# A change to a kernel

A Trainium2 kernel in raw Bass. Each change is traced through the code before it is run; then its result is given, and at the end why.

## The inputs

From the reference program:

~~~python
kernel_name = 'mk_sandwich_d1_jaxref_r8_1535c7'
~~~

The reference program's inputs, by name, type and shape:

~~~text
L0_attn_x: float32 [4, 512, 256]
L0_attn_q_project: float32 [2048, 256]
L0_attn_k_project: float32 [512, 256]
L0_attn_v_project: float32 [512, 256]
L0_attn_q_bias: float32 [2048]
L0_attn_k_bias: float32 [512]
L0_attn_v_bias: float32 [512]
L0_attn_o_project: float32 [256, 2048]
L0_attn_ln_weight: float32 [256]
L0_ffn_ln1_w: float32 [256]
L0_ffn_wq: float32 [256, 2048]
L0_ffn_wk: float32 [256, 512]
L0_ffn_wv: float32 [256, 512]
L0_ffn_wo: float32 [2048, 256]
L0_ffn_ln2_w: float32 [256]
L0_ffn_gate_w: float32 [256, 8]
L0_ffn_w1: float32 [8, 256, 1024]
L0_ffn_w2: float32 [8, 1024, 256]
L0_ffn_w3: float32 [8, 256, 1024]
~~~

## The kernel

This version passes the check below. Parts that the changes do not touch are left out, as marked.

~~~python
from contextlib import ExitStack
import concourse.bass as bass
from concourse import mybir
F32 = mybir.dt.float32
F32R = mybir.dt.float32r
BF16 = mybir.dt.bfloat16
I32 = mybir.dt.int32
U32 = mybir.dt.uint32
ALU = mybir.AluOpType
ACT = mybir.ActivationFunctionType
AX_X = mybir.AxisListType.X
P = 128
B, S, H = 4, 512, 256
T = B * S
TILES = T // P
KT = H // P
QT = S // P
G = 4
QROWS = 512
QTILES = QROWS // P
WROWS = QROWS + 2 * P
PROJ = WROWS // P
T_K, T_V = QTILES, QTILES + 1
STEPS = B * G
D1, D2 = 128, 64
E, F = 8, 1024
FT = F // P
TOPK = 2
SLOTS = 256
BLOCKS = (TOPK * T + E * (SLOTS - 1)) // SLOTS
SA = SLOTS // P
LN_EPS = 1e-5
RMS_A_EPS = 1e-6
RMS_B_EPS = 1e-5
MASKED = -1e30
Q_ORDER = (0, 1, 3, 2)
LAG = 6
VALUES_LAG = 2
N_SCORE = 4
N_PROB = 8
N_TURN = 2
DOWN_LAG = 3
N_UP = 4
SPLIT_LAG = 4
N_GATED = 4
def program(nc, x_in, cos_in, sin_in, wa_in, ba_in, oa_in,
            wb_in, ob_in, ln_in, gate_in, w1_in, w2_in, w3_in, out):
    with ExitStack() as ctx:
        def sb(name, shape, dt=F32, stack=ctx):
            return stack.enter_context(nc.sbuf_tensor(name, shape, dt))
        def sem(name):
            return ctx.enter_context(nc.semaphore(name))
        bank = [ctx.enter_context(nc.psum_tensor(f"bank{i}", [P, 512], F32)) for i in range(8)]
        score_bank, turn_bank, o_bank, x_bank = bank[0:4], bank[4:6], bank[6], bank[7]
        up_bank, down_bank, router_bank, slot_bank = bank[0:4], bank[4:6], bank[6], bank[7]
        slot_rows = nc.dram_tensor("slot_rows", (BLOCKS * SLOTS, H), F32).ap()
        slot_results = nc.dram_tensor("slot_results", (BLOCKS * SLOTS, H), F32).ap()
        x = sb("x", [P, TILES, H])
        acc = sb("acc", [P, TILES, H])
        second_keys = ExitStack()
        k_hi = sb("k_hi", [P, 2, 2, S], F32R, stack=second_keys)
        k_lo = sb("k_lo", [P, 2, 2, S], F32R, stack=second_keys)
        second_keys.close()
        first_keys = ExitStack()
# ... lines 65 to 106 left out
        wo_lo = sb("wo_lo", [P, QTILES, H], F32R, stack=both)
        projected = sb("projected", [P, 2, S], stack=both)
        vT = sb("vT", [P, S], stack=both)
        v = sb("v", [P, 2, QT, P], stack=both)
# ... lines 111 to 175 left out
        scattered = sem("scattered")
        weights_loaded = [sem("weights_even_loaded"), sem("weights_odd_loaded")]
        block_loaded = [sem("block_even_loaded"), sem("block_odd_loaded")]
        block_turned = sem("block_turned")
        block_high_ready = sem("block_high_ready")
        block_T_ready = sem("block_T_ready")
        w13_high_ready = sem("w13_high_ready")
        w13_ready = sem("w13_ready")
        w2_high_ready = sem("w2_high_ready")
        w2_ready = sem("w2_ready")
        product_ready = sem("product_ready")
        gated_high_ready = sem("gated_high_ready")
        up_ready = sem("up_ready")
        relu_ready = sem("relu_ready")
        gated_ready = sem("gated_ready")
        down_done = sem("down_done")
        result_ready = sem("result_ready")
        result_stored = [sem("result_even_stored"), sem("result_odd_stored")]
        gathered = [sem(f"gathered{b}") for b in range(B)]
        stored = sem("stored")
        out_ready = sem("out_ready")
        def attention_sems(tag):
            names = ["w_loaded", "w_high_ready", "w_ready", "wo_loaded", "wo_high_ready", "wo_ready",
                     "oT_high_ready", "proj_psum_ready", "x_bank_empty", "cos_ready", "sin_ready",
                     "high_ready", "q_ready", "k_ready", "v_psum_ready", "scores_ready", "max_ready", "probs_ready",
                     "rinv_ready", "norm_ready", "pt_psum_ready", "pt_ready", "o_psum_ready", "o_bank_empty",
                     "y_psum_ready"]
            return {n: sem(f"{n}_{tag}") for n in names}
        class Phase:
            def __init__(self, number, head, w_dram, o_dram, slots):
                self.number = number
                self.first = number == 0
                self.sems = attention_sems("ab"[number])
                self.units = QROWS // head * QT
                self.group = self.units // QTILES
                self.w_dram, self.o_dram = w_dram, o_dram
                self.slots = {u: list(ev) for u, ev in slots.items()}
                for j in range(QTILES):
                    u = (j + 1) * self.group - 1 + LAG + VALUES_LAG
                    self.slots.setdefault(u % self.units, []).append(("values", j, -(u // self.units)))
            def events(self, u, kind):
                return [e for e in self.slots.get(u, []) if kinds[kind](e)]
            def values_before(self, u, back):
                slot, d = (u - back, 0) if u >= back else (self.units + u - back, -1)
                return [(e[1], e[2] + d) for e in self.slots.get(slot, []) if e[0] == "values"]
            def before(self, of, event, kind):
                n = 0
                for u in range(self.units):
                    for e in self.slots.get(u, []):
                        if e == event:
                            return n
                        n += kinds[kind](e) and e[2] in of
                raise ValueError(event)
            def per_step(self, of, kind):
                return sum(kinds[kind](e) and e[2] in of for ev in self.slots.values() for e in ev)
            def number_of(self, s, event, kind):
                start = PROLOGUE[kind]
                if isinstance(s, int) and s == 0:
                    return start + self.before((0, 1), event, kind)
                if isinstance(s, int) and s == STEPS - 1:
                    of = (-1, 0)
                elif isinstance(s, int) and s == STEPS:
                    of = (-1,)
                else:
                    of = (-1, 0, 1)
                full = self.per_step((-1, 0, 1), kind)
                start += self.per_step((0, 1), kind)
                if isinstance(s, int) and s == STEPS:
                    return (start + full * (STEPS - 2) + self.per_step((-1, 0), kind)
                            + self.before(of, event, kind))
                return full * (s - 1) + start + self.before(of, event, kind)
            def parity_of(self, s, parity, event):
                return self.number_of(s if isinstance(s, int) else 2 - parity, event, "rotate") % 2
            def two_before(self, s, event):
                row = [e for u in sorted(self.slots) for e in self.events(u, "rotate")]
                n = row.index(event)
                _, t, d = row[n - 2]
                d -= n < 2
                return ("k_ready", s + d + 1) if t == T_K else ("q_ready", QTILES * (s + d) + t + 1)
        kinds = {
            "x": lambda e: e[0] in ("project", "output"),
# ... lines 257 to 260 left out
        FIRST_TILES = (T_K, 0, 1, 2)
        PROLOGUE = {"x": 4, "o": 0, "project": 4, "rotate": 4}
        phases = [
            Phase(0, D1, wa_in, oa_in, {
                0: [("project", 3, 0)], 1: [("split_o", 0, -1)], 2: [("project", T_V, 0)],
                3: [("split_o", 1, -1)], 4: [("split_o", 2, -1)], 6: [("turn_v", 0, 0), ("split_o", 3, -1)],
                5: [("project", T_K, 1)], 7: [("project", 0, 1)], 9: [("project", 1, 1)],
                10: [("output", 0, -1)], 12: [("output", 1, -1)], 14: [("project", 2, 1)]}),
            Phase(1, D2, wb_in, ob_in, {
                0: [("project", 3, 0)], 2: [("project", T_V, 0)], 3: [("split_o", 0, -1)],
                5: [("turn_v", 0, 0), ("split_o", 1, -1)], 6: [("split_o", 2, -1)], 7: [("split_o", 3, -1)],
                9: [("project", T_K, 1)], 11: [("output", 0, -1)], 14: [("output", 1, -1)],
                17: [("project", 0, 1)], 21: [("project", 1, 1)], 26: [("project", 2, 1)]}),
        ]
        PROBS0, PTPSUM0, PT0, OPSUM0 = N_SCORE, N_PROB, N_TURN, 2
        PRODUCT0, DOWN0, RESULT0 = N_UP, FT, 2
        def steps(eng, slot, ph):
            def step(s, parity, of, upto=ph.units):
                for u in range(upto):
                    slot(s, parity, u, of)
            step(0, 0, (0, 1))
            with eng.Fori(0, (STEPS - 2) // 2) as pair:
                step(2 * pair + 1, 1, (-1, 0, 1))
                step(2 * pair + 2, 0, (-1, 0, 1))
            step(STEPS - 1, 1, (-1, 0))
            step(STEPS, 0, (-1,), max(u for u, ev in ph.slots.items() if any(e[2] == -1 for e in ev)) + 1)
        def unit_at(ph, s, u, back, of):
            if u >= back:
                return (s, u - back) if 0 in of else None
            return (s - 1, ph.units + u - back) if -1 in of else None
        block = ctx.enter_context(nc.Block())
        @block.sync
        def _(sp):
# ... lines 294 to 300 left out
            def load_w(ph, s):
                sp.dma_start(w_qkv[:, :, :], ph.w_dram[bass.ds((s % G) * H, H), :]
                             .rearrange("(k p) n -> p k n", p=P)).then_inc(ph.sems["w_loaded"], 16)
            def load_wo(ph, s):
                sp.dma_start(w_o[:, :, :], ph.o_dram[bass.ds((s % G) * QROWS, QROWS), :]
                             .rearrange("(k p) n -> p k n", p=P)).then_inc(ph.sems["wo_loaded"], 16)
            def load_expert(j, par):
                e = sp.value_load(block_expert[0:1, bass.ds(j, 1)], min_val=0, max_val=E - 1)
                for dst, src, rows in ((w13[par][:, 0, :, :], w1_in, H), (w13[par][:, 1, :, :], w3_in, H),
                                       (w2[par][:, :, :], w2_in, F)):
                    sp.dma_start(dst, src[bass.ds(e * rows, rows), :].rearrange("(k p) n -> p k n", p=P))\
                        .then_inc(weights_loaded[par], 16)
            def load_block(j, par):
                sp.dma_start(slot_tok[:, par, :, :], slot_rows[bass.ds(j * SLOTS, SLOTS), :]
                             .rearrange("(a p) h -> p a h", p=P)).then_inc(block_loaded[par], 16)
            def store_result(j, par):
                sp.wait_ge(result_ready, RESULT0 + j + 1)
                sp.dma_start(slot_results[bass.ds(j * SLOTS, SLOTS), :].rearrange("(a p) h -> p a h", p=P),
                             result[:, par, :, :]).then_inc(result_stored[par], 16)
            rows = slot_rows.rearrange("(p r) h -> p (r h)", p=P)
            width = rows.shape[1]
            sp.wait_ge(acc_cleared, 3)
            pieces = list(range(0, width, TILES * H))
            for at in pieces:
                n = min(TILES * H, width - at)
                sp.dma_start(rows[:, at:at + n], acc[:, :, :].rearrange("p i h -> p (i h)")[:, 0:n])\
                    .then_inc(rows_cleared, 16)
            for ph in phases:
                c = ph.sems
                load_w(ph, 0)
# ... lines 331 to 340 left out
                load_wo(ph, STEPS - 1)
                sp.wait_ge(c["x_bank_empty"], ph.number_of(STEPS, ("output", 1, -1), "x") + 1)
            sp.wait_ge(experts_ready, 1)
            load_expert(0, 0)
# ... lines 345 to 348 left out
            def next_block(j, par):
                sp.wait_ge(w13_ready, FT * (j - 1))
                sp.wait_ge(w2_ready, FT * (j - 1))
                load_expert(j, par)
                sp.wait_ge(block_turned, j - 1)
                load_block(j, par)
                store_result(j - 2, par)
# ... lines 356 to 365 left out
        def _(pool):
# ... lines 367 to 374 left out
                .then_inc(consts_ready, 1)
            pool.iota(block_start_i[:, :, :], pattern=[[SLOTS, BLOCKS], [0, E]], base=0, channel_multiplier=0)\
                .then_inc(consts_ready, 1)
            pool.memset(acc[:, :, :], 0.0).then_inc(acc_cleared, 1)
            pool.memset(ones[:, :], 1.0).then_inc(acc_cleared, 1)
            pool.wait_ge(consts_ready, 4)
            pool.tensor_copy(identity_b[:, :], identity[:, :]).then_inc(small_ready, 1)
            pool.tensor_copy(causal_b[:, :], causal[:, :]).then_inc(small_ready, 1)
            pool.tensor_copy(iota_e[:, :, :], iota_i[:, :, :]).then_inc(small_ready, 1)
            pool.tensor_copy(block_start[:, :, :], block_start_i[:, :, :]).then_inc(small_ready, 1)
            pool.memset(ones_b[:, :], 1.0).then_inc(small_ready, 1)
            pool.wait_ge(small_ready, 5)
            pool.affine_select(out=earlier_b[:, :], in_=ones_b[:, :], compare_op=ALU.is_gt, fill=0.0,
                               base=0, pattern=[[1, P]], channel_multiplier=-1).then_inc(small_ready, 1)
            pool.wait_ge(acc_cleared, 4)
            pool.wait_ge(tables_loaded, 5 * 16)
            def attention(ph):
                c = ph.sems
                def take_projected(sp_, t, parity, i, x_number, number):
                    pool.wait_ge(c["x_bank_empty"], x_number + 1)
                    if ph.first:
                        pool.tensor_tensor(times_cos[:, i, :], projected[:, i, :], cosT[:, :], ALU.mult)\
                            .then_inc(c["cos_ready"], 1)
                        return
                    high_seen = number + 1
                    if t < T_K:
                        if not (isinstance(sp_, int) and sp_ == 0):
                            pool.wait_ge(c["scores_ready"], (sp_ - 1) * ph.units + (t + 1) * ph.group)
                        halves = (slice(0, D2), slice(D2, P))
                        for n in range(2):
                            part = projected[halves[n], i, :]
                            ins = pool.tensor_tensor(q_hl[halves[n], 2 * t + n, :], part,
                                                     ones[halves[n], 0:1].broadcast_to([D2, S]), ALU.mult)
                        ins.then_inc(c["high_ready"], 1)
                        pool.wait_ge(c["high_ready"], high_seen)
                        for n in range(2):
                            ins = pool.tensor_tensor(q_hl[halves[1 - n], 2 * t + n, :], projected[halves[n], i, :],
                                                     q_hl[halves[n], 2 * t + n, :].bitcast(F32), ALU.subtract)
                        ins.then_inc(c["q_ready"], 1)
                        pool.wait_ge(c["q_ready"], QTILES * sp_ + t + 1)
                        return
                    buf = parity
                    for kv in range(2):
                        rows = slice(kv * D2, (kv + 1) * D2)
                        for half in range(2):
                            part = projected[rows, i, :]
                            ins = pool.tensor_tensor(k_hi[half * D2:(half + 1) * D2, buf, kv, :], part,
                                                     ones[rows, 0:1].broadcast_to([D2, S]), ALU.mult)
                    ins.then_inc(c["high_ready"], 1)
                    pool.wait_ge(c["high_ready"], high_seen)
                    for kv in range(2):
                        rows = slice(kv * D2, (kv + 1) * D2)
                        for half in range(2):
                            ins = pool.tensor_tensor(k_lo[half * D2:(half + 1) * D2, buf, kv, :],
                                                     projected[rows, i, :], k_hi[rows, buf, kv, :].bitcast(F32),
                                                     ALU.subtract)
                    ins.then_inc(c["k_ready"], 1)
                    pool.wait_ge(c["k_ready"], sp_ + 1)
                def split_w(t, number):
                    cols = slice(t * P, (t + 1) * P)
                    pool.wait_ge(c["w_high_ready"], number + 1)
                    pool.tensor_tensor(w_lo[:, :, cols], w_qkv[:, :, cols], w_hi[:, :, cols].bitcast(F32),
                                       ALU.subtract).then_inc(c["w_ready"], 1)
                    pool.wait_ge(c["w_ready"], number + 1)
                def split_wo(s, j):
                    pool.wait_ge(c["wo_high_ready"], s + 1)
                    pool.tensor_tensor(wo_lo[:, j, :], w_o[:, j, :], wo_hi[:, j, :].bitcast(F32), ALU.subtract)\
                        .then_inc(c["wo_ready"], 1)
                    pool.wait_ge(c["wo_ready"], QTILES * s + j + 1)
                for n, t in enumerate(FIRST_TILES + (3, T_V)):
                    split_w(t, n)
                for n, t in enumerate(FIRST_TILES):
                    take_projected(0, t, 0, n % 2, n, n)
                for n, t in enumerate(FIRST_TILES):
                    split_w(t, PROJ + n)
                def slot(s, parity, u, of):
                    for e in ph.slots.get(u, []):
                        kind, arg, d = e
                        if d not in of:
                            continue
                        if kinds["rotate"](e):
                            take_projected(s + d, arg, (parity + d) % 2, ph.parity_of(s, parity, e),
                                           ph.number_of(s, e, "x"), ph.number_of(s, e, "rotate"))
                        elif kind == "split_o":
                            split_wo(s + d, arg)
                    for e in ph.slots.get(u - 1, []):
                        kind, arg, d = e
                        if kind == "project" and d in of and 1 in of:
                            split_w(arg, ph.number_of(s, e, "project") + PROJ)
                steps(pool, slot, ph)
            attention(phases[0])
            attention(phases[1])
            pool.wait_ge(slots_ready, TOPK)
            pool.wait_ge(rows_cleared, 16 * len(range(0, BLOCKS * SLOTS // P * H, TILES * H)))
            for i in range(TILES):
                for n in range(TOPK):
                    pool.indirect_dma_start(out=slot_rows, out_offset=bass.IndirectOffsetOnAxis(
                        ap=slot_of[n][:, i:i + 1], axis=0), in_=htok[:, i, :], in_offset=None)\
                        .then_inc(scattered, 16)
            def split_w2(j, par):
                for f in range(FT):
                    pool.wait_ge(down_done, FT * j + f + 1)
                    pool.tensor_tensor(w2_hi[:, f, :], w2[par][:, f, :], ones[:, 0:1].broadcast_to([P, H]), ALU.mult)\
                        .then_inc(w2_high_ready, 1)
                    pool.wait_ge(w2_high_ready, FT * j + f + 1)
                    pool.tensor_tensor(w2_lo[:, f, :], w2[par][:, f, :], w2_hi[:, f, :].bitcast(F32), ALU.subtract)\
                        .then_inc(w2_ready, 1)
            for j in range(2):
# ... lines 483 to 498 left out
        def _(pe):
            def turn_rows(norm):
                for b in range(B):
                    pe.wait_ge(rows_ready, B * norm + b + 1)
                    for k in range(KT):
                        for i in range(QT):
                            mm = pe.transpose(bank[KT * b + k][:, i * P:(i + 1) * P],
                                              htok[:, QT * b + i, k * P:(k + 1) * P], identity[:, :])
                        mm.then_inc(rows_turned, 1)
                pe.wait_ge(hT_ready, B * KT * (norm + 1))
            def attention(ph):
                c = ph.sems
                def project(sp_, t, x_number, number):
                    if x_number is not None:
                        pe.wait_ge(c["x_bank_empty"], x_number)
                    pe.wait_ge(c["w_ready"], number + 1)
                    rows, cols = bass.ds(sp_ // G * S, S), slice(t * P, (t + 1) * P)
                    for k in range(KT):
                        pe.matmul(x_bank[:, :], w_hi[:, k, cols], hT_hi[:, k, rows], start=(k == 0), stop=False)
                        pe.matmul(x_bank[:, :], w_hi[:, k, cols], hT_lo[:, k, rows], start=False, stop=False)
                        mm = pe.matmul(x_bank[:, :], w_lo[:, k, cols], hT_hi[:, k, rows],
                                       start=False, stop=(k == KT - 1))
                    mm.then_inc(c["proj_psum_ready"], 1)
                def turn_v(x_number, o_number):
                    pe.wait_ge(c["x_bank_empty"], x_number + 1)
                    if not (isinstance(o_number, int) and o_number == 0):
                        pe.wait_ge(c["o_bank_empty"], o_number)
                    for i in range(QT):
                        mm = pe.transpose(o_bank[:, i * P:(i + 1) * P], vT[:, i * P:(i + 1) * P], identity[:, :])
                    mm.then_inc(c["v_psum_ready"], 1)
                def scores(s, parity, u):
# ... lines 530 to 534 left out
                    if u == 0:
                        pe.wait_ge(c["k_ready"], s + 1)
                    pe.wait_ge(c["probs_ready"], s * ph.units + u + 1)
                    if ph.first:
                        pe.matmul(dst[:, 0:w], qT[:, h, q * P:w], kT[:, parity, 0:w], start=True, stop=False)
                    else:
                        kv, wide = h // 4, max(w, 2 * P)
                        for n, part in enumerate((k_hi, k_lo)):
                            pe.matmul(dst[:, 0:wide], q_hl[:, h, q * P:w], part[:, parity, kv, 0:wide],
                                      start=(n == 0), stop=False)
                    pe.matmul(dst[:, q * P:w], identity_b[:, :], causal_b[:, :], start=False, stop=True)\
                        .then_inc(c["scores_ready"], 1)
                def turn(s, u):
                    q = Q_ORDER[u % QT]
                    pe.wait_ge(c["norm_ready"], s * ph.units + u + 1)
                    pe.wait_ge(c["pt_ready"], s * ph.units + u + 1)
                    for k in range(q + 1):
                        mm = pe.transpose(turn_bank[u % N_TURN][:, k * P:(k + 1) * P],
                                          probs[:, u % N_PROB, k * P:(k + 1) * P], identity[:, :])
                    mm.then_inc(c["pt_psum_ready"], 1)
                def values(s, parity, j, o_number):
                    pe.wait_ge(c["o_bank_empty"], o_number)
                    pe.wait_ge(c["pt_ready"], PT0 + s * ph.units + (j + 1) * ph.group)
                    for k in range(QT):
                        if ph.first:
                            mm = pe.matmul(o_bank[:, k * P:S], v[:, parity, k, :], probsT[:, j % 2, 0, k, k * P:S],
                                           start=(k == 0), stop=(k == QT - 1))
                        else:
                            kv = j // 2
                            for i in range(2):
                                mm = pe.matmul(o_bank[i * D2:(i + 1) * D2, k * P:S],
                                               v[:, parity, k, kv * D2:(kv + 1) * D2],
                                               probsT[:, j % 2, i, k, k * P:S], start=(k == 0), stop=(k == QT - 1))
                    mm.then_inc(c["o_psum_ready"], 1)
                def output(s, i, x_number, o_number):
                    if i == 0:
                        pe.wait_ge(c["wo_ready"], QTILES * (s + 1))
                        pe.wait_ge(c["o_bank_empty"], o_number + 1)
                    pe.wait_ge(c["x_bank_empty"], x_number)
                    for q in range(2 * i, 2 * i + 2):
                        half, rows = x_bank[:, (q % 2) * H:(q % 2 + 1) * H], slice(q * P, (q + 1) * P)
                        for j in range(QTILES):
                            pe.matmul(half, oT_hi[:, j, rows], wo_hi[:, j, :], start=(j == 0), stop=False)
                            pe.matmul(half, oT_hi[:, j, rows], wo_lo[:, j, :], start=False, stop=False)
                            mm = pe.matmul(half, oT_lo[:, j, rows], wo_hi[:, j, :],
                                           start=False, stop=(j == QTILES - 1))
                    mm.then_inc(c["y_psum_ready"], 1)
# ... lines 582 to 585 left out
                def slot(s, parity, u, of):
                    if 0 in of and u < ph.units:
                        scores(s, parity, u)
                    back = unit_at(ph, s, u, LAG, of)
                    if back:
                        turn(*back)
                    for e in ph.slots.get(u, []):
                        kind, arg, d = e
                        if d not in of:
                            continue
                        if kind == "project":
                            project(s + d, arg, ph.number_of(s, e, "x"), ph.number_of(s, e, "project"))
                        elif kind == "turn_v":
                            turn_v(ph.number_of(s, ("project", T_V, 0), "x"), ph.number_of(s, e, "o"))
                        elif kind == "values":
                            values(s + d, (parity + d) % 2, arg, ph.number_of(s, e, "o"))
                        elif kind == "output":
                            output(s + d, arg, ph.number_of(s, e, "x"),
                                   ph.number_of(s, ("values", QTILES - 1, -1), "o"))
# ... lines 605 to 607 left out
            for ph in phases:
                turn_rows(ph.number)
                attention(ph)
            turn_rows(2)
            for i in range(TILES):
# ... lines 613 to 622 left out
            def turn_block(j, par):
                pe.wait_ge(block_loaded[par], 16 * (j // 2 + 1))
                if not (isinstance(j, int) and j == 0):
                    pe.wait_ge(block_T_ready, j)
                for k in range(KT):
                    for a in range(SA):
                        mm = pe.transpose(slot_bank[:, k * SLOTS + a * P:k * SLOTS + (a + 1) * P],
                                          slot_tok[:, par, a, k * P:(k + 1) * P], identity[:, :])
                mm.then_inc(block_turned, 1)
            def expert_block(j, par, last=False):
                def up(f):
                    dst = up_bank[f % N_UP]
                    cols = slice(f * P, (f + 1) * P)
                    pe.wait_ge(product_ready, FT * j + f + 1)
                    pe.wait_ge(w13_ready, FT * j + f + 1)
                    for n in range(2):
                        half = dst[:, n * SLOTS:(n + 1) * SLOTS]
                        for k in range(KT):
                            pe.matmul(half, w13_hi[:, n, k, cols], slot_hi[:, par, k, :], start=(k == 0), stop=False)
                            pe.matmul(half, w13_hi[:, n, k, cols], slot_lo[:, par, k, :], start=False, stop=False)
                            mm = pe.matmul(half, w13_lo[:, n, k, cols], slot_hi[:, par, k, :],
                                           start=False, stop=(k == KT - 1))
                    mm.then_inc(up_ready, 1)
                def down(f):
# ... lines 647 to 651 left out
                    for a in range(SA):
                        half, rows = down_bank[par][:, a * H:(a + 1) * H], slice(a * P, (a + 1) * P)
                        pe.matmul(half, gated_hi[:, i, rows], w2_hi[:, f, :], start=(f == 0 and a == 0), stop=False,
                                  skip_group_check=True)
                        pe.matmul(half, gated_hi[:, i, rows], w2_lo[:, f, :], start=False, stop=False,
                                  skip_group_check=True)
                        mm = pe.matmul(half, gated_lo[:, i, rows], w2_hi[:, f, :], start=False, stop=(f == FT - 1),
                                       skip_group_check=True)
                    mm.then_inc(down_done, 1)
# ... lines 661 to 674 left out
        def _(act):
            roots = [0]
            def root_of_square():
                roots[0] += 1
                act.wait_ge(root_asked, roots[0])
                act.activation(root[:, :], square[:, :], ACT.Sqrt).then_inc(root_ready, 1)
            def take_rows(norm):
                if norm == 0:
                    act.wait_ge(tables_loaded, 5 * 16)
                dst, done = (hT, hT_ready) if norm == 2 else (hT_hi, hT_high_ready)
                for b in range(B):
                    for k in range(KT):
                        act.wait_ge(rows_turned, B * KT * norm + KT * b + k + 1)
                        act.activation(dst[:, k, b * S:(b + 1) * S], bank[KT * b + k][:, :], ACT.Copy,
                                       scale=ln_w[:, norm, k:k + 1]).then_inc(done, 1)
            def attention(ph):
                c = ph.sems
                act.sem_inc(c["probs_ready"], PROBS0)
                act.sem_inc(c["pt_ready"], PT0)
                def split_w(t, number, step):
                    if t == T_K:
                        act.wait_ge(c["w_loaded"], 16 * (step + 1))
                    if not (isinstance(number, int) and number < PROJ):
                        act.wait_ge(c["proj_psum_ready"], number + 1 - PROJ)
                    cols = slice(t * P, (t + 1) * P)
                    act.activation(w_hi[:, :, cols], w_qkv[:, :, cols], ACT.Copy).then_inc(c["w_high_ready"], 1)
                def split_wo(s):
                    act.wait_ge(c["wo_loaded"], 16 * (s + 1))
                    if not (isinstance(s, int) and s == 0):
                        act.wait_ge(c["y_psum_ready"], 2 * s)
                    act.activation(wo_hi[:, :, :], w_o[:, :, :], ACT.Copy).then_inc(c["wo_high_ready"], 1)
                def take_values(s, j):
                    act.wait_ge(c["o_psum_ready"], OPSUM0 + QTILES * s + j + 1)
                    if j == 0 and not (isinstance(s, int) and s == 0):
                        act.wait_ge(c["y_psum_ready"], 2 * s)
                    act.activation(oT_hi[:, j, :], o_bank[:, :], ACT.Copy).then_inc(c["oT_high_ready"], 1)
                def take_projection(sp_, t, i, number, before):
                    act.wait_ge(c["proj_psum_ready"], number + 1)
                    if t == T_V:
                        dst = vT[:, :]
                        before = ("v_psum_ready", sp_)
                    else:
                        dst = projected[:, i, :]
                    if before[0] and not (isinstance(before[1], int) and before[1] == 0):
                        act.wait_ge(c[before[0]], before[1])
                    if ph.first:
                        ins = act.activation(dst, x_bank[:, :], ACT.Identity, bias=bias[:, bass.ds(sp_ % G, 1), t])
                    elif t < T_K:
                        ins = act.activation(dst, x_bank[:, :], ACT.Copy, scale=D2 ** -0.5)
                    else:
                        ins = act.activation(dst, x_bank[:, :], ACT.Copy)
                    ins.then_inc(c["x_bank_empty"], 1)
                def take_v(sp_, parity):
                    act.wait_ge(c["v_psum_ready"], sp_ + 1)
                    act.activation(v[:, parity, :, :], o_bank[:, :].rearrange("p (i d) -> p i d", i=QT), ACT.Copy)\
                        .then_inc(c["o_bank_empty"], 1)
                def exponentials(s, u):
                    w = (Q_ORDER[u % QT] + 1) * P
                    i = u % N_PROB
                    act.wait_ge(c["max_ready"], s * ph.units + u + 1)
                    act.wait_ge(c["pt_psum_ready"], s * ph.units + u + 1)
                    act.activation(probs[:, i, 0:w], score_bank[u % N_SCORE][:, 0:w], ACT.Exp,
                                   bias=negmax[:, i:i + 1], accum_out=rowsum[:, i:i + 1])\
                        .then_inc(c["probs_ready"], 1)
                def take_turned(s, u):
                    q = Q_ORDER[u % QT]
                    j = u // ph.group
                    i = 0 if ph.first else u // QT % 2
                    act.wait_ge(c["pt_psum_ready"], PTPSUM0 + s * ph.units + u + 1)
                    if u % ph.group == 0:
                        act.wait_ge(c["o_psum_ready"], QTILES * s + j + 1)
                    act.activation(probsT[:, j % 2, i, 0:q + 1, q * P:(q + 1) * P],
                                   turn_bank[u % N_TURN][:, 0:(q + 1) * P].rearrange("p (k n) -> p k n", n=P),
                                   ACT.Copy).then_inc(c["pt_ready"], 1)
                for n, t in enumerate(FIRST_TILES + (3, T_V)):
                    split_w(t, n, 0)
                for n, t in enumerate(FIRST_TILES):
                    before = ("k_ready", 1) if n == 2 else ("q_ready", max(n - 2, 0))
                    take_projection(0, t, n % 2, n, before)
                for n, t in enumerate(FIRST_TILES):
                    split_w(t, PROJ + n, 1)
                def slot(s, parity, u, of):
                    back = unit_at(ph, s, u, LAG, of)
                    if back:
                        take_turned(*back)
                    if 0 in of and u < ph.units:
                        exponentials(s, u)
                    for j, d in ph.values_before(u, 1):
                        if d in of:
                            take_values(s + d, j)
                    for e in ph.slots.get(u, []):
                        kind, arg, d = e
                        if d not in of:
                            continue
                        if kind == "project" and arg == T_V:
                            take_projection(s + d, arg, None, ph.number_of(s, e, "project"), None)
                        elif kind == "project":
                            take_projection(s + d, arg, ph.parity_of(s, parity, e), ph.number_of(s, e, "project"),
                                            ph.two_before(s, e))
                        elif kind == "turn_v":
                            take_v(s + d, (parity + d) % 2)
                        elif kind == "split_o" and arg == 0:
                            split_wo(s + d)
                    for e in ph.slots.get(u - 1, []):
                        kind, arg, d = e
                        if kind == "project" and d in of and 1 in of:
                            split_w(arg, ph.number_of(s, e, "project") + PROJ, s + d + 1)
                steps(act, slot, ph)
            root_of_square()
            root_of_square()
            take_rows(0)
            attention(phases[0])
            for _ in range(3):
                root_of_square()
            take_rows(1)
            attention(phases[1])
            root_of_square()
            take_rows(2)
            act.wait_ge(e_shifted, 1)
            act.activation(e_prob[:, :, :], pick[:, :, :], ACT.Exp).then_inc(e_exp_ready, 1)
            def take_block(j, par):
                act.wait_ge(block_turned, j + 1)
                for k in range(KT):
                    ins = act.activation(slot_hi[:, par, k, :], slot_bank[:, k * SLOTS:(k + 1) * SLOTS], ACT.Copy,
                                         scale=ln_w[:, 2, k:k + 1])
                ins.then_inc(block_high_ready, 1)
            def split_high(j, par, f):
                cols = slice(f * P, (f + 1) * P)
                if f == 0:
                    act.wait_ge(weights_loaded[par], 48 * (j // 2 + 1))
                act.wait_ge(down_done, FT * j + f + 1)
                act.activation(w13_hi[:, :, :, cols].rearrange("p n k c -> p (n k) c"),
                               w13[par][:, :, :, cols].rearrange("p n k c -> p (n k) c"), ACT.Copy)\
                    .then_inc(w13_high_ready, 1)
            def expert_block(j, par, last=False):
                for f in range(FT + SPLIT_LAG):
                    if f < FT:
                        act.wait_ge(up_ready, FT * j + f + 1)
                        act.activation(rectified[:, f % N_UP, :], up_bank[f % N_UP][:, 0:SLOTS], ACT.Relu)\
                            .then_inc(relu_ready, 1)
# ... lines 815 to 829 left out
            expert_block(BLOCKS - 1, 0, True)
            root_of_square()
        @block.vector
        def _(dve):
            count = [0, 0]
            def link(ins):
                count[0] += 1
                ins.then_inc(dve_step, 1)
                dve.wait_ge(dve_step, count[0])
            def moments(src):
                for i in range(TILES):
                    ins = dve.bn_stats(stats[:, i, :], src[:, i, :])
                link(ins)
                for i in range(TILES):
                    ins = dve.bn_aggr(mv[:, i, :], stats[:, i, :])
                link(ins)
            mean, var = mv[:, :, 0], mv[:, :, 1]
            def inverse_root(dst, src, eps):
                count[1] += 1
                dve.tensor_scalar(square[:, :], src, eps, None, ALU.add).then_inc(root_asked, 1)
                dve.wait_ge(root_ready, count[1])
                link(dve.reciprocal(dst[:, :], root[:, :]))
            def minus_mean_times(inv):
                link(dve.scalar_tensor_tensor(out=shift[:, :], in0=mean, scalar=-1.0, in1=inv[:, :],
                                              op0=ALU.mult, op1=ALU.mult))
            def scaled(dst, src, factor, sum_sem=None):
                for i in range(TILES):
                    ins = dve.tensor_scalar(dst[:, i, :], src[:, i, :], factor[:, i:i + 1], shift[:, i:i + 1],
                                            ALU.mult, ALU.add)
                    if sum_sem is not None and i % QT == QT - 1:
                        ins.then_inc(sum_sem, 1)
                if sum_sem is None:
                    link(ins)
            def times(dst, src, factor):
                for i in range(TILES):
                    ins = dve.tensor_scalar(dst[:, i, :], src[:, i, :], factor[:, i:i + 1], None, ALU.mult)
                    if i % QT == QT - 1:
                        ins.then_inc(rows_ready, 1)
            def norm_of_norm(eps):
                moments(x)
                inverse_root(inv1, var, LN_EPS)
                link(dve.tensor_tensor(scale[:, :], inv1[:, :], inv1[:, :], ALU.mult))
                link(dve.tensor_tensor(scale[:, :], scale[:, :], var, ALU.mult))
                inverse_root(inv2, scale[:, :], eps)
            def add_norm_of_acc():
                moments(acc)
                inverse_root(inv1, var, LN_EPS)
                minus_mean_times(inv1)
                scaled(acc, acc, inv1)
                return dve.tensor_tensor(x[:, :, :], x[:, :, :], acc[:, :, :], ALU.add)
            def attention(ph):
                c = ph.sems
                def rotate(sp_, t, parity, i, x_number, number):
                    queries = t < T_K
                    dve.wait_ge(c["x_bank_empty"], x_number + 1)
                    dve.tensor_tensor(times_sin[0:D1 // 2, i, :], projected[D1 // 2:D1, i, :],
                                      sinT[D1 // 2:D1, :], ALU.mult)
                    dve.tensor_tensor(times_sin[D1 // 2:D1, i, :], projected[0:D1 // 2, i, :],
                                      sinT[0:D1 // 2, :], ALU.mult).then_inc(c["sin_ready"], 1)
                    dve.wait_ge(c["sin_ready"], number + 1)
                    dve.wait_ge(c["cos_ready"], number + 1)
                    if queries and not (isinstance(sp_, int) and sp_ == 0):
                        dve.wait_ge(c["scores_ready"], (sp_ - 1) * ph.units + (t + 1) * ph.group)
                    dst = qT[:, t, :] if queries else kT[:, parity, :]
                    dve.tensor_tensor(dst, times_cos[:, i, :], times_sin[:, i, :], ALU.add)\
                        .then_inc(c["q_ready" if queries else "k_ready"], 1)
                def maximum(s, u):
                    i = u % N_PROB
                    dve.wait_ge(c["scores_ready"], s * ph.units + u + 1)
                    dve.tensor_reduce(negmax[:, i:i + 1], score_bank[u % N_SCORE][:, 0:(Q_ORDER[u % QT] + 1) * P], AX_X,
                                      ALU.max, negate=True).then_inc(c["max_ready"], 1)
                def invert(s, u):
                    i = u % N_PROB
                    dve.wait_ge(c["probs_ready"], PROBS0 + s * ph.units + u + 1)
                    dve.reciprocal(rinv[:, i:i + 1], rowsum[:, i:i + 1]).then_inc(c["rinv_ready"], 1)
                def normalise(s, u):
                    i = u % N_PROB
                    w = (Q_ORDER[u % QT] + 1) * P
                    dve.wait_ge(c["rinv_ready"], s * ph.units + u + 1)
                    dve.tensor_scalar(probs[:, i, 0:w], probs[:, i, 0:w], rinv[:, i:i + 1], None, ALU.mult)\
                        .then_inc(c["norm_ready"], 1)
                def take_values(s, j):
                    dve.wait_ge(c["oT_high_ready"], QTILES * s + j + 1)
                    dve.tensor_tensor(oT_lo[:, j, :], o_bank[:, :], oT_hi[:, j, :].bitcast(F32), ALU.subtract)\
                        .then_inc(c["o_bank_empty"], 1)
                def add_output(s, i, x_number):
                    dve.wait_ge(c["y_psum_ready"], 2 * s + i + 1)
                    dve.wait_ge(c["x_bank_empty"], x_number)
                    b = s // G
                    dst = acc[:, bass.ds(b * QT + 2 * i, 2), :]
                    dve.tensor_tensor(dst, dst, x_bank[:, :].rearrange("p (i h) -> p i h", i=2), ALU.add)\
                        .then_inc(c["x_bank_empty"], 1)
                for b in range(B):
                    for k in range(KT):
                        dve.wait_ge(hT_high_ready, B * KT * ph.number + KT * b + k + 1)
                        cols = slice(b * S, (b + 1) * S)
                        dve.scalar_tensor_tensor(out=hT_lo[:, k, cols], in0=bank[KT * b + k][:, :],
                                                 scalar=ln_w[:, ph.number, k:k + 1],
                                                 in1=hT_hi[:, k, cols].bitcast(F32),
                                                 op0=ALU.mult, op1=ALU.subtract).then_inc(hT_ready, 1)
                if ph.first:
                    for n, t in enumerate(FIRST_TILES):
                        rotate(0, t, 0, n % 2, n, n)
                def slot(s, parity, u, of):
                    back = unit_at(ph, s, u, 2, of)
                    if back:
                        invert(*back)
                    if 0 in of and u < ph.units:
                        maximum(s, u)
                    if back:
                        normalise(*back)
                    for j, d in ph.values_before(u, 2):
                        if d in of:
                            take_values(s + d, j)
                    if ph.first and u >= 1:
                        for e in ph.events(u - 1, "rotate"):
                            if e[2] in of:
                                rotate(s + e[2], e[1], (parity + e[2]) % 2, ph.parity_of(s, parity, e),
                                       ph.number_of(s, e, "x"), ph.number_of(s, e, "rotate"))
                    for e in ph.slots.get(u, []):
                        if e[0] == "output" and e[2] in of:
                            add_output(s + e[2], e[1], ph.number_of(s, e, "x"))
                if ph.first:
                    dve.wait_ge(acc_cleared, 3)
                    dve.wait_ge(rows_cleared, 16 * len(range(0, BLOCKS * SLOTS // P * H, TILES * H)))
                steps(dve, slot, ph)
                dve.wait_ge(c["x_bank_empty"], ph.number_of(STEPS, ("output", 1, -1), "x") + 1)
            dve.wait_ge(x_loaded, 16)
            norm_of_norm(RMS_A_EPS)
            link(dve.tensor_tensor(scale[:, :], inv1[:, :], inv2[:, :], ALU.mult))
            minus_mean_times(scale)
            scaled(htok, x, scale, rows_ready)
            attention(phases[0])
            link(add_norm_of_acc())
            norm_of_norm(RMS_B_EPS)
            minus_mean_times(inv1)
            scaled(acc, x, inv1)
            times(htok, acc, inv2)
            attention(phases[1])
            moments(acc)
            link(dve.tensor_tensor(scale[:, :], mean, mean, ALU.mult))
# ... lines 971 to 981 left out
            link(dve.tensor_tensor(pick[:, :, :], pick[:, :, :],
                                   e_max[:, :].unsqueeze(2).broadcast_to([P, TILES, E]), ALU.subtract))
            dve.sem_inc(e_shifted, 1)
            dve.wait_ge(e_exp_ready, 1)
# ... lines 986 to 1034 left out
            def take_block(j, par):
                dve.wait_ge(block_high_ready, j + 1)
                for k in range(KT):
                    ins = dve.scalar_tensor_tensor(out=slot_lo[:, par, k, :], in0=slot_bank[:, k * SLOTS:(k + 1) * SLOTS],
                                                   scalar=ln_w[:, 2, k:k + 1], in1=slot_hi[:, par, k, :].bitcast(F32),
                                                   op0=ALU.mult, op1=ALU.subtract)
                ins.then_inc(block_T_ready, 1)
            def split_low(j, par, f):
                cols = slice(f * P, (f + 1) * P)
                dve.wait_ge(w13_high_ready, FT * j + f + 1)
                dve.tensor_tensor(w13_lo[:, :, :, cols].rearrange("p n k c -> p (n k) c"),
                                  w13[par][:, :, :, cols].rearrange("p n k c -> p (n k) c"),
                                  w13_hi[:, :, :, cols].rearrange("p n k c -> p (n k) c").bitcast(F32), ALU.subtract)\
                    .then_inc(w13_ready, 1)
            def expert_block(j, par, last=False):
                for f in range(FT + SPLIT_LAG):
# ... lines 1051 to 1056 left out
                    if 1 <= f <= FT:
                        i = g % N_GATED
                        dve.wait_ge(gated_high_ready, FT * j + g + 1)
                        dve.tensor_tensor(gated_lo[:, i, :], gated[:, i, :], gated_hi[:, i, :].bitcast(F32),
                                          ALU.subtract).then_inc(gated_ready, 1)
                    if f == FT and not last:
                        take_block(j + 1, 1 - par)
# ... lines 1064 to 1085 left out
def kernel(**inputs):
# ... lines 1087 to 1090 left out
    def tiles(n, count):
        return a[n].reshape(G, count, H).transpose(0, 2, 1)
    def columns(n, count):
        return a[n].reshape(H, G, count).transpose(1, 0, 2)
# ... lines 1095 to 1119 left out
    args = {k: nc.dram_tensor(f"{k}_dram", v.shape, mybir.dt.from_np(v.dtype), kind="ExternalInput").ap()
            for k, v in arrays.items()}
    result = nc.dram_tensor("result_dram", (T, H), F32, kind="ExternalOutput").ap()
# ... lines 1123 to 1126 left out
~~~

## The check

Each version is built for the chip and then run in the instruction-level simulator with its race detector on. The run must end, and the outputs must be finite and agree with the reference within bounds. A version can fail by a data race, a semaphore race, a deadlock, NaN or inf, wrong values, a read of memory that it has not written, or a refusal by the build. The simulator fills memory that was never written with NaN and refuses most reads of bytes that still belong to an earlier tile.

## Change 1, to the kernel above

~~~diff
--- before.py
+++ after.py
@@ -444,7 +444,8 @@
                 for n, t in enumerate(FIRST_TILES + (3, T_V)):
                     split_w(t, n)
                 for n, t in enumerate(FIRST_TILES):
-                    take_projected(0, t, 0, n % 2, n, n)
+                    if ph.first or t != T_K:
+                        take_projected(0, t, 0, n % 2, n, n)
                 for n, t in enumerate(FIRST_TILES):
                     split_w(t, PROJ + n)
                 def slot(s, parity, u, of):
@@ -748,6 +749,9 @@
                                    ACT.Copy).then_inc(c["pt_ready"], 1)
                 for n, t in enumerate(FIRST_TILES + (3, T_V)):
                     split_w(t, n, 0)
+                for n in range(3 if ph.number else 2):
+                    root_of_square()
+                take_rows(ph.number)
                 for n, t in enumerate(FIRST_TILES):
                     before = ("k_ready", 1) if n == 2 else ("q_ready", max(n - 2, 0))
                     take_projection(0, t, n % 2, n, before)
@@ -780,14 +784,8 @@
                         if kind == "project" and d in of and 1 in of:
                             split_w(arg, ph.number_of(s, e, "project") + PROJ, s + d + 1)
                 steps(act, slot, ph)
-            root_of_square()
-            root_of_square()
-            take_rows(0)
-            attention(phases[0])
-            for _ in range(3):
-                root_of_square()
-            take_rows(1)
-            attention(phases[1])
+            for ph in phases:
+                attention(ph)
             root_of_square()
             take_rows(2)
             act.wait_ge(e_shifted, 1)
@@ -912,6 +910,18 @@
                     dve.wait_ge(c["oT_high_ready"], QTILES * s + j + 1)
                     dve.tensor_tensor(oT_lo[:, j, :], o_bank[:, :], oT_hi[:, j, :].bitcast(F32), ALU.subtract)\
                         .then_inc(c["o_bank_empty"], 1)
+                def split_first_keys():
+                    dve.wait_ge(c["x_bank_empty"], 1)
+                    both_halves = [(kv, slice(kv * D2, (kv + 1) * D2), slice(half * D2, (half + 1) * D2))
+                                   for kv in range(2) for half in range(2)]
+                    for kv, rows, half in both_halves:
+                        ins = dve.tensor_copy(k_hi[half, 0, kv, :], projected[rows, 0, :])
+                    ins.then_inc(c["high_ready"], 1)
+                    dve.wait_ge(c["high_ready"], 1)
+                    for kv, rows, half in both_halves:
+                        ins = dve.tensor_tensor(k_lo[half, 0, kv, :], projected[rows, 0, :],
+                                                k_hi[rows, 0, kv, :].bitcast(F32), ALU.subtract)
+                    ins.then_inc(c["k_ready"], 1)
                 def add_output(s, i, x_number):
                     dve.wait_ge(c["y_psum_ready"], 2 * s + i + 1)
                     dve.wait_ge(c["x_bank_empty"], x_number)
@@ -930,6 +940,8 @@
                 if ph.first:
                     for n, t in enumerate(FIRST_TILES):
                         rotate(0, t, 0, n % 2, n, n)
+                else:
+                    split_first_keys()
                 def slot(s, parity, u, of):
                     back = unit_at(ph, s, u, 2, of)
                     if back:
~~~

### Trace

1. The hunks, in order.
- Pool prologue: for phase 1 `take_projected(0, T_K, ...)` is skipped. This touches k_hi, k_lo buffer 0, `high_ready_b` and `k_ready_b`.
- ACT `attention`: `root_of_square()` (2 or 3 times) and `take_rows(ph.number)` now come after the two `sem_inc`s and the six first `split_w`. This touches w_hi, w_qkv, hT_hi, all banks, `w_high_ready`, `root_asked`, `rows_turned`.
- ACT tail: the separate calls become a loop over `phases`.
- DVE: the new `split_first_keys` copies projected[rows, 0] into k_hi, subtracts into k_lo, and uses `x_bank_empty_b`, `high_ready_b`, `k_ready_b`.
- DVE `attention`: an `else` branch calls it in phase 1, after the hT_lo loop.

2. ACT order: do the root counts still pair? `for n in range(3 if ph.number else 2)` gives 2 for phase 0 and 3 for phase 1. DVE asks twice in `norm_of_norm(RMS_A_EPS)`, then once in `add_norm_of_acc` and twice in `norm_of_norm(RMS_B_EPS)`. The running count goes 2, then 5, as before. It pairs.

3. Can the early wait on `w_loaded` deadlock? In phase 0, `split_w(T_K, 0, 0)` waits for `w_loaded_a` >= 16. SP issues that load after `sp.wait_ge(acc_cleared, 3)` and the clearing DMAs. Pool's two printed memsets raise `acc_cleared` with no ACT wait before them; the rest of that count lies in left-out lines. In phase 1, SP first waits `x_bank_empty_a` at its final value, raised by DVE's last `add_output`, which DVE issues before it asks for a root. The printed lines show no cycle.

4. Is phase 1's early write of w_hi safe? It used to follow `take_rows(1)`, whose `rows_turned` wait came after PE's whole phase 0. Now only `w_loaded_b` >= 16 stands before it. SP's load follows `x_bank_empty_a` final, which follows DVE's last `add_output`, which waits `y_psum_ready_a` from PE's last output matmuls. The Trainium skill's page on TensorE says matmuls start and complete in program order, so earlier projections have read w_hi.

5. Pool also reads w_hi. At s = 14, with `of` = (-1, 0, 1), the d = 1 projects make Pool split T_K, 0, 1, 2 once more for a step 16 that PE never projects. Does anything order those reads? Each ends with `pool.wait_ge(c["w_ready"], number + 1)`, so it has completed before Pool's later `split_wo`. Those raise `wo_ready`; PE's `output` waits `QTILES * (s + 1)`; `y_psum_ready`, `x_bank_empty` and SP's load follow. The chain closes.

6. The early credits: `act.sem_inc(c["probs_ready"], PROBS0)` for phase 1 now precedes `take_rows(1)`. PE reaches `scores` only after `turn_rows(1)`, which ends in `pe.wait_ge(hT_ready, B * KT * (norm + 1))`, that is 16. All eight banks are drained by then. The credits do no harm.

7. New DVE operands. For kv = 1, half = 0, the copy reads projected[64:128, 0] and writes k_hi[0:64, 0, 1], SBUF to SBUF, 64 partitions and 512 elements. The subtract reads projected[64:128] and k_hi[64:128, 0, 1], both starting at partition 64, so its two inputs share a quadrant. That k_hi piece is written by the kv = 1, half = 1 copy. Every piece read by the second loop is written by the first. As for the F32R destination of `tensor_copy`, the Trainium skill does not say how the Vector engine rounds it.

8. Whose bytes did k_hi hold? It is opened in `second_keys`, closed before `first_keys`, so the bytes may be shared with phase 0 buffers. DVE waits `x_bank_empty_b` >= 1, which follows PE's first phase 1 projection and so all PE reads of phase 0. Pool's phase 0 rotation products were consumed by DVE's own `rotate` behind `cos_ready`. Ordered.

9. Now `high_ready_b`. Before the change all its increments came from Pool, in order: T_K gave 1, query tile 0 gave 2 and so on. Each was followed by `pool.wait_ge(c["high_ready"], high_seen)`. Now DVE's last copy gives one increment and Pool gives the others.
Pool's first item is t = 0 with n = 1: it waits `x_bank_empty_b` >= 2, writes q_hl halves, increments `high_ready_b`, and then waits for >= 2. DVE gives only one in all, so that 2 needs both DVE's increment and Pool's own. Pool's wait is sound in value.

10. DVE's wait is `dve.wait_ge(c["high_ready"], 1)`. Can Pool's increment meet it before DVE's last copy is complete? Pool needs `x_bank_empty_b` = 2, the second ACT projection. ACT's n = 1 entry has `before = ("q_ready", max(n - 2, 0))` = ("q_ready", 0), and `take_projection` skips the wait for 0. So ACT evacuates x_bank for query tile 0 into projected[:, 1] as soon as PE delivers it, without `k_ready_b`. PE's `project` for that tile depends on `x_bank_empty` and `w_ready`, neither raised by DVE in the prologue.
Only n = 2 has `("k_ready", 1)`, which guards projected[:, 0].

11. Is any other edge placed between DVE's copies and Pool's first multiply? The removed T_K call held `pool.wait_ge(c["k_ready"], sp_ + 1)`, that is >= 1, and that wait is gone in this prologue. In `take_projected` with sp_ = 0, the `scores_ready` wait is skipped for t < T_K. Pool's six `split_w` before it need only `w_high_ready_b`, satisfied early by ACT. So no edge runs from DVE's increment to Pool's first.
Two schedules exist: DVE's increment makes 1 and Pool's 2, or Pool's makes 1 and DVE's 2. In the second, DVE passes its wait while a copy may still be writing k_hi.

12. The consequence: the subtract reads k_hi written by the preceding copies on the same engine. The Trainium skill's VectorE page states that the drain does not make a same-engine read-after-write safe and that a semaphore is needed. When Pool's increment stands in, the k_hi read is unprotected. The cause is a threshold of 1 that two unordered engines can each reach.

13. Remaining places. `k_ready_b`: DVE makes it 1; Pool's next increment, for step 1's keys, comes after `x_bank_empty` counts that need ACT's n = 2 wait on `k_ready` >= 1, so 2 is ordered. `take_projected` in later slots keeps `high_seen = number + 1`, and the totals still match: T_K, 0, 1, 2 give four.

14. Weighing: the ACT move closes by the `w_loaded_b` chain, and roots, credits and operands close. The fault is `dve.wait_ge(c["high_ready"], 1)`, which either DVE's copy or Pool's query tile 0 can meet, with nothing ordering the two. The actual timing may favour DVE, leaving values right, but a race detector works on the missing order. The resulting k_hi hazard is the secondary form. A semaphore race is the forecast.

Verdict before the run: it fails with a semaphore race (chance of passing: 7 in 100).

### Result

The version failed with a semaphore race.

~~~text
SemaphoreRace: Pool (I-654) increments semaphore 183:high_ready_b from 1 to 2 and is not ordered after DVE (I-8811)'s wait for it >= 1, which can be met by DVE (I-8809) (incremented it to 1) and also by this update: on hardware the wait may pass after either.
~~~

## Trying a fix

Steps 10 and 11 found this: I-8811 is the DVE wait for `high_ready_b` >= 1, I-8809 DVE's last copy, and I-654 Pool's unordered increment for query tile 0. Pool must wait for DVE's increment first; waiting for `k_ready_b` would also order it, but holds Pool through the subtractions.

~~~diff
--- before.py
+++ after.py
@@ -447,4 +447,6 @@
                     if ph.first or t != T_K:
                         take_projected(0, t, 0, n % 2, n, n)
+                    else:
+                        pool.wait_ge(c["high_ready"], 1)
                 for n, t in enumerate(FIRST_TILES):
                     split_w(t, PROJ + n)
~~~

Pool's first increment now follows the increment that DVE's wait counts, so only DVE can supply the 1. No deadlock shows: DVE needs hT and `x_bank_empty_b` = 1, whose Pool work is in earlier `split_w` calls. Totals stay the same. `k_ready_b` stays ordered through ACT's n = 2 wait before Pool's step 1 keys. The remaining risk is a hidden later fault, such as the rounding of the DVE copy into k_hi; a pass is likely. Chance of passing: 87 in 100.

The patched version passed the check.

The run confirms, in the simulator and not on a chip, that Pool's wait for DVE's increment removes the race, and no later fault showed. The patch cures the fault, but orders more than the data needs: Pool's first multiplies into `q_hl` can no longer overlap DVE's copies into `k_hi`. Pool's tile 0 subtracts already needed a count of 2, so DVE's increment too. DVE keeps the key split; no other printed place needs mending.

## Why change 1 failed

The deciding rule, which the message applies: an increment that a wait does not count, but that could meet it in place of a counted one, must be ordered after the wait, or after the increments that the wait counts. Before the change Pool made every increment of `high_ready_b` and every wait on it, in its own order. After it, Pool's increment for query tile 0 was ordered after neither DVE's wait nor DVE's increment.

Harm on a chip is not shown. The VectorE page measured that one intervening DVE op removes the stale read; here at least two stand between each copy that is read and its first reader.

The trace in hindsight. The forecast was right, and by the reported cause. Steps 9 to 11 decided it, and they hold. Step 12 overstates the VectorE page, which names one intervening DVE op as well as a semaphore as removing the stale read. It missed that three DVE ops stand between the first copy and its reader, and two between the last copy and its reader. Step 3 touched left-out lines for part of the `acc_cleared` count and said so. The pass of the patched version settles, for the simulator only, the doubts over the earlier ACT splits, the credits and the F32R `tensor_copy`. The missing guard of step 12 follows from the same race and is restored in the patched version, where only DVE's increment can meet DVE's wait.

To carry over. When part of a counted semaphore's increments moves to another engine, check for each wait that every increment it does not count, but that could meet it in place of a counted one, is ordered after the wait or after the increments that it counts. Check too whether a wait that ordered the engines left with a removed call.
